# A change to a kernel

A Trainium2 kernel in raw Bass. Each change is traced through the code before it is run; then its result is given, and at the end why.

## The inputs

From the reference program:

~~~python
kernel_name = 'mk_adj_preln_d4_adj_r2_0ffb12'
~~~

The reference program's inputs, by name, type and shape:

~~~text
x: float32 [8, 2048, 128]
adj: float32 [2048, 2048]
L0_gnn_W: float32 [128, 128]
L1_gnn_W: float32 [128, 128]
L1_gnn_a: float32 [256, 1]
L2_gnn_Wg0: float32 [128, 128]
L2_gnn_bg0: float32 [128]
L2_gnn_Wg1: float32 [128, 128]
L2_gnn_bg1: float32 [128]
L2_gnn_Wih: float32 [4, 512, 128]
L2_gnn_Whh: float32 [4, 512, 128]
L2_gnn_bih: float32 [4, 512]
L2_gnn_bhh: float32 [4, 512]
L3_gnn_W1: float32 [256, 128]
L3_gnn_b1: float32 [256]
L3_gnn_g1: float32 [256]
L3_gnn_be1: float32 [256]
L3_gnn_W2: float32 [128, 256]
L3_gnn_b2: float32 [128]
L3_gnn_g2: float32 [128]
L3_gnn_be2: float32 [128]
~~~

## The kernel

This version passes the check below. Parts that the changes do not touch are left out, as marked.

~~~python
import concourse.bass as bass
from concourse import mybir
from contextlib import ExitStack
F32 = mybir.dt.float32
F32R = mybir.dt.float32r
U8 = mybir.dt.uint8
I32 = mybir.dt.int32
ALU = mybir.AluOpType
ACT = mybir.ActivationFunctionType
AX = mybir.AxisListType
P = 128
B, N, D = 8, 2048, 128
T = N // P
W = B * D
EPS = 1e-5
ALPHA = 0.2
# ... lines 17 to 19 left out
SPREAD = 40.0
CH = 4
CW = N // CH
RING = 4
class Tile:
    def __init__(self, off, i=None):
        self.off, self.i = off, i
    @property
    def n(self):
        return self.off if self.i is None else self.i * 2 + self.off
    @property
    def pair(self):
        return self.off // 2 if self.i is None else self.i + self.off // 2
    @property
    def par(self):
        return self.off % 2
    def __add__(self, k):
        return Tile(self.off + k, self.i)
    def __sub__(self, k):
        return Tile(self.off - k, self.i)
    def within(self, lo, hi):
        return self.i is not None or lo <= self.off < hi
# ... lines 42 to 49 left out
class Chain:
    def __init__(self, eng, sem, links):
        self.eng, self.sem, self.links = eng, sem, links
    def step(self, t):
        self.base, self.k = t * self.links, 0
    def link(self, ins):
        self.k += 1
        assert self.k <= self.links
        ins.then_inc(self.sem, 1)
        self.eng.wait_ge(self.sem, self.base + self.k)
def over(col, width):
    return col.unsqueeze(2).to_broadcast([col.shape[0], col.shape[1], width])
class Program:
    def __init__(self, nc, ctx):
        self.nc, self.ctx, self.live = nc, ctx, []
    def sem(self, name):
        self.live.append(self.nc.alloc_semaphore(name))
        return self.live[-1]
# ... lines 68 to 70 left out
            def _(pool):
                for sem in self.live:
                    pool.sem_clear(sem)
        for sem in self.live:
            self.nc.release_semaphore(sem)
        self.live = []
    def sems(self, name, n=2):
        return [self.sem(f"{name}{k}") for k in range(n)]
    def sb(self, ctx, name, shape, dt=F32):
        return ctx.enter_context(self.nc.sbuf_tensor(name, shape, dt))
    def ps(self, ctx, name, shape):
        return ctx.enter_context(self.nc.psum_tensor(name, shape, F32))
# ... lines 83 to 90 left out
        self.scale = prog.sb(ctx, f"{name}_scale", [P, blocks])
        self.shift = prog.sb(ctx, f"{name}_shift", [P, blocks])
        self.half = prog.sb(ctx, f"{name}_half", [P, blocks])
        self.own = prog.sem(f"{name}_own")
# ... lines 95 to 98 left out
    def vector(self, dve, t, x, later, part=None):
        lo, hi = part or (0, self.blocks)
        for b in range(lo, hi):
            last = dve.bn_stats(self.six[:, b], x[:, b])
        if hi < self.blocks:
            return
        chain = Chain(dve, self.own, 2)
        chain.step(t)
        chain.link(last)
        dve.memset(self.carrier[:, :], 0.0)
        for b in range(self.blocks):
            last = dve.bn_aggr(self.mv[:, b], self.six[:, b])
        chain.link(last)
        if later:
            dve.wait_ge(self.scaled, t)
        dve.tensor_scalar(self.minus_mean[:, :], self.mv[:, :, 0], -1.0, None, ALU.mult)
        dve.tensor_scalar(self.var_eps[:, :], self.mv[:, :, 1], EPS, None, ALU.add).then_inc(self.measured, 1)
# ... lines 116 to 126 left out
    def scalar(self, act, t, x, out, done, part=None):
        lo, hi = part or (0, self.blocks)
        if lo == 0:
            act.wait_ge(self.scaled, t + 1)
        for b in range(lo, hi):
            last = act.activation(out[:, b], x[:, b], ACT.Relu, bias=self.shift[:, b:b + 1],
                                  scale=self.scale[:, b:b + 1])
        if hi == self.blocks:
            last.then_inc(done, 1)
UPPER = [sum(T - k for k in range(t)) * P for t in range(T + 1)]
def degrees(prog, io, keep, up_d, lo_d, x_tiles, a_col, wc_t):
    nc = prog.nc
    XR = 3
    with ExitStack() as ctx:
# ... lines 141 to 147 left out
        scale = prog.sb(ctx, "d_scale", [P, T * B])
# ... lines 149 to 157 left out
        sem = lambda s: prog.sem(f"d_{s}")
# ... lines 159 to 161 left out
        measured, powered, own = sem("measured"), sem("powered"), sem("own")
# ... lines 163 to 165 left out
        GW = GT * B
        ident, ones = keep["ident"], keep["ones"]
        cut = lambda t: slice(UPPER[t], UPPER[t + 1])
        block = ctx.enter_context(nc.Block())
        @block.sync
        def _(sp):
            sp.dma_start(acol[:, :], a_col).then_inc(wa_in, 16)
            sp.dma_start(wct[:, :], wc_t).then_inc(wa_in, 16)
            for t in range(T):
                sp.dma_start(up[:, cut(t)], up_d[:, cut(t)]).then_inc(a_in[t], 16)
                sp.dma_start(lo[:, cut(t)], lo_d[:, cut(t)]).then_inc(a_in[t], 16)
                if t >= XR:
                    sp.wait_ge(stats_own, t - XR + 1)
                sp.dma_start(xt[:, t % XR], x_tiles[t]).then_inc(x_in[t % XR], 16)
        @block.gpsimd
        def _(pool):
            pool.memset(ident[:, :], 0.0).then_inc(set_up, 1)
            pool.memset(ones[:, :], 1.0).then_inc(set_up, 1)
            pool.wait_ge(set_up, 2)
            pool.affine_select(out=ident[:, :], in_=ident[:, :], compare_op=ALU.not_equal, fill=1.0,
                               base=0, pattern=[[-1, P]], channel_multiplier=1).then_inc(set_up, 1)
            pool.memset(keep["halves"][:, :], -0.5).then_inc(set_up, 1)
            pool.memset(half[:, :], -0.5).then_inc(set_up, 1)
            pool.wait_ge(set_up, 5)
            for g in range(GROUPS):
                pool.wait_ge(measured, g + 1)
                pool.tensor_tensor(scale[:, g * GW:(g + 1) * GW], var[:, g * GW:(g + 1) * GW],
                                   half[:, g * GW:(g + 1) * GW], ALU.pow).then_inc(powered, 1)
            pool.wait_ge(own, 4)
            pool.tensor_tensor(keep["dinv"][:, :], small[:, 1], keep["halves"][:, :], ALU.pow).then_inc(powered, 1)
        @block.scalar
        def _(act):
            for t in range(T):
                act.wait_ge(added, t + 1)
                act.activation(lo[:, cut(t)], up[:, cut(t)], ACT.Relu,
                               accum_out=sym[:, t:t + 1]).then_inc(relued, 1)
# ... lines 202 to 251 left out
        def _(pe):
            pe.wait_ge(wa_wide, 2)
            for k in range(2):
                pe.matmul(pw[:, k], wide_a[:, k], wct[:, :], start=True, stop=True).then_inc(wa_summed, 1)
            for t in range(T - 1):
                pe.wait_ge(relued, t + 1)
                for u in range(t + 1, T):
                    at = UPPER[t] + (u - t) * P
                    last = pe.matmul(pc[:, u:u + 1], lo[:, at:at + P], ones[:, 0:1], start=(t == 0 and u == 1),
                                     stop=(t == u - 1), skip_group_check=True)
            last.then_inc(columned, 1)
def laplacian(prog, io, keep, x_tiles, w_d):
    nc = prog.nc
    R = 3
    PIECES = CH * T
    with ExitStack() as ctx:
# ... lines 268 to 277 left out
        wsb = prog.sb(ctx, "l0_w", [P, D])
# ... lines 279 to 282 left out
        acc = prog.ps(ctx, "l0_acc", [P, B, CW])
        ident = keep["ident"]
        sem, sems = (lambda s: prog.sem(f"l0_{s}")), (lambda s, n: prog.sems(f"l0_{s}", n))
        raw_in, x_in, w_in = sems("raw_in", R), sems("x_in", 2), sem("w_in")
# ... lines 287 to 290 left out
        used, summed, copied, projected = sem("used"), sem("summed"), sems("copied", 2), sem("projected")
        relued, x_done, h_done, scored = sem("relued"), sem("x_done"), sem("h_done"), sem("scored")
        x_out, h_out = sems("x_out", CH), sem("h_out")
        own, deg_own, rs_turned, rs_copied, rs_out = sem("own"), sem("deg_own"), sem("rs_turned"), sem("rs_copied"), sem("rs_out")
        block = ctx.enter_context(nc.Block())
# ... lines 296 to 310 left out
        FINISH, ADD, NORMALISE, SCORE = 1, (2, 5, 8, 11), (3, 6, 9, 12), (4, 7, 10, 13)
# ... lines 312 to 423 left out
        def _(pool):
            ln.pool_setup(pool)
            for own_ln in ln_end:
                own_ln.pool_setup(pool)
            for t in range(T - CH):
                ln.pool(pool, t, h_done, t > 0)
            for own_ln in ln_end:
                own_ln.pool(pool, 0, h_done, False)
            pool.wait_ge(own, 3)
            pool.tensor_tensor(keep["dinv3"][:, :], keep["deg3"][:, :], keep["halves"][:, :], ALU.pow)
        @block.vector
        def _(dve):
            wa_own = Chain(dve, sem("wa_own"), 3)
            def add(gp):
# ... lines 438 to 446 left out
                if diagonal(gp):
                    at = s % CH * P
# ... lines 449 to 567 left out
def spread(prog, io, keep, name, jobs):
# ... lines 569 to 579 left out
    with ExitStack() as ctx:
# ... lines 581 to 589 left out
        row = prog.sb(ctx, n_("row"), [P, N])
        wsb = [prog.sb(ctx, n_(f"w{k}"), [P, j["w"].shape[1]]) for k, j in enumerate(jobs)]
# ... lines 592 to 594 left out
        acc = prog.ps(ctx, n_("acc"), [P, B, CW])
        ident = keep["ident"]
        sem, sems = (lambda s: prog.sem(n_(s))), (lambda s, n: prog.sems(n_(s), n))
        raw_in, h_in, w_in, row_in = sems("raw_in", RING), sems("h_in", 2), sem("w_in"), sem("row_in")
        fixed, a_high, a_low, used = sem("fixed"), sem("a_high"), sem("a_low"), sem("used")
# ... lines 600 to 603 left out
        block = ctx.enter_context(nc.Block())
# ... lines 605 to 622 left out
        def _(sp):
# ... lines 624 to 636 left out
            def weights():
# ... lines 638 to 678 left out
        def _(act):
# ... lines 680 to 686 left out
            def features(h):
# ... lines 688 to 692 left out
                act.activation(g_hi[:, h % T], hraw[:, h % 2], ACT.Relu if kind == "L2b" else ACT.Copy,
                               scale=sc).then_inc(g_high, 1)
# ... lines 695 to 719 left out
        def _(dve):
            def fix(gp):
                if gp < TOTAL and diagonal(gp):
                    at = gp % CH * P
# ... lines 724 to 789 left out
        def _(pe):
            def chunk(ch):
                n, c = chunks[ch]
                for s in range(T):
# ... lines 794 to 808 left out
                    if s < T - 1:
                        last.then_inc(used, 1)
            def project(ch):
                n, c = chunks[ch]
                kind = jobs[n]["kind"]
                for r in range(UNITS[kind]):
# ... lines 815 to 824 left out
                    else:
# ... lines 826 to 829 left out
                        last = pe.matmul(acc[:, b], wsb[n][:, k * P:(k + 1) * P], ut[:, b], start=True, stop=True)
                    last.then_inc(projected, 1)
            if deep:
                pe.transpose(acc[0:T, 0, 0:P], keep["dinv3"][:, :], ident[:, :]).then_inc(d_turned, 1)
            for ch in range(len(chunks)):
                chunk(ch)
                if ch == 0:
                    pe.wait_ge(w_in, w_loads)
                project(ch)
def attention(prog, io, keep, weights):
    nc = prog.nc
    with ExitStack() as ctx:
        mT = prog.sb(ctx, "c_mT", [P, T, N], U8)
        wsb = prog.sb(ctx, "c_w", [P, D])
        bounds = prog.sb(ctx, "c_bounds", [P, 3, B])
# ... lines 845 to 947 stand in the diff
    with ExitStack() as ctx:
        hb = prog.sb(ctx, "n_hb", [P, 2, T, D + 1])
        row = prog.sb(ctx, "n_row", [P, 2, N])
# ... lines 951 to 961 stand in the diff
        ident = keep["ident"]
        sem, sems = (lambda s: prog.sem(f"n_{s}")), (lambda s: prog.sems(f"n_{s}"))
# ... lines 964 to 993 stand in the diff
                    if b.within(2, B + 1):
                        store(b - 2)
                    if b.within(1, B + 1):
                        if b.within(2, B + 1):
                            sp.wait_ge(x_out, b.n * 16 - 16)
                        sp.dma_start(xt[:, :, :], batch_view(io["x1"])[b.n - 1]).then_inc(x_in, 16)
                batches(sp, slot)
                store(Tile(B - 1))
                sp.wait_ge(x_out, 16 * B)
# ... lines 1003 to 1019 stand in the diff
                    ln.scalar(act, b.n, xt[:, :, :], hn[:, :, :], h_done, blocks)
# ... lines 1021 to 1027 stand in the diff
                                   scale=cols[:, b.par, 2, j:j + 1]).then_inc(raised, 1)
                def slot(b):
# ... lines 1030 to 1035 stand in the diff
                            normalise(b - 1, NORMALISE[j])
# ... lines 1037 to 1042 stand in the diff
                        dve.wait_ge(raised, b.n * T - T)
                    dve.tensor_scalar(cols[:, b.par], factors[:, :, b.n, :], 1.0, None, ALU.mult)\
                       .then_inc(cols_set, 1)
                def mask(b, j):
# ... lines 1047 to 1053 stand in the diff
                    dve.scalar_tensor_tensor(pr[:, j % DEPTH].rearrange("p (c i) -> p c i", i=P),
                                             e[:, j % DEPTH].rearrange("p (c i) -> p c i", i=P),
# ... lines 1056 to 1073 stand in the diff
                    dve.wait_ge(projected, b.n * QUARTERS + q + 1)
                    xq = xt[:, QT * q:QT * q + QT]
                    dve.tensor_tensor(xq, pq[:, 1, :].rearrange("p (c j) -> p c j", j=D), xq, ALU.add)\
                       .then_inc(x_done, 1)
                columns(Tile(0))
                def slot(b):
# ... lines 1080 to 1085 stand in the diff
                            q = ADD.index(j)
                            add(b - 1, q)
                            dve.wait_ge(x_done, b.n * QUARTERS - QUARTERS + q + 1)
                            ln.vector(dve, b.n - 1, xt[:, :, :], b.within(2, B + 1), (QT * q, QT * q + QT))
                        if b.within(0, B - 1) and j == COLUMNS:
                            columns(b + 1)
# ... lines 1092 to 1100 stand in the diff
                    pe.wait_ge(masked, b.n * T + j + 1)
# ... lines 1102 to 1117 stand in the diff
                    if q or b.within(1, B):
                        pe.wait_ge(x_done, b.n * QUARTERS + q)
                    for c in range(QT):
                        last = pe.matmul(pq[:, 1, c * D:(c + 1) * D], ut[:, c], wsb[:, :], start=True, stop=True)
                    last.then_inc(projected, 1)
                def slot(b):
                    for j in range(T):
                        if b.within(0, B):
                            accumulate(b, j)
                        if b.within(1, B + 1) and j in TURN:
                            turn(b - 1, TURN.index(j))
                        if b.within(1, B + 1) and j in PROJECT:
                            project(b - 1, PROJECT.index(j))
                batches(pe, slot)
def attention_wide(prog, io, keep, shared):
    nc = prog.nc
    BANK = 3
    NBANK = -(-T // BANK)
    QUARTERS, QT = 4, T // 4
    TURN, PROJECT, COPY, ADD = ([k + 2 * q for q in range(QUARTERS)] for k in (2, 3, 4, 5))
    MEASURE, NORMALISE, MAXIMA, TURN_ROWS, COPY_ROWS = 12, {13: (0, 6), 14: (6, 11), 15: (11, 16)}, 8, 10, 11
    batch_view = lambda d: d.rearrange("t p b f -> b p t f")
    mT, wsb, bounds = shared["mT"], shared["wsb"], shared["bounds"]
    with ExitStack() as ctx:
        mrow = prog.sb(ctx, "c_mrow", [P, T, N], U8)
        hb = prog.sb(ctx, "c_hb", [P, 2, T, D + 1])
        s2row = prog.sb(ctx, "c_s2row", [P, N])
# ... lines 1145 to 1157 left out
        rec = prog.sb(ctx, "c_rec", [P, NBANK * BANK])
        acc = prog.ps(ctx, "c_acc", [P, NBANK, 512])
        pq = prog.ps(ctx, "c_pq", [P, 2, 512])
        ln = LayerNorm(prog, ctx, "cln", T)
        ident = keep["ident"]
        sem, sems = (lambda s: prog.sem(f"c_{s}")), (lambda s: prog.sems(f"c_{s}"))
        ones_set, mrow_set, adj_in = sem("ones_set"), sem("mrow_set"), sems("adj_in")
        h_in, row_in = sems("h_in"), sem("row_in")
        max_own, maxed = sem("max_own"), sem("maxed")
        r_turned, r_copied, r_out, r_in = sem("r_turned"), sem("r_copied"), sem("r_out"), sems("r_in")
        z_ready, exped, masked, used = sem("z_ready"), sem("exped"), sem("masked"), sem("used")
        rec_own, normed = sem("rec_own"), sem("normed")
        u_turned, ut_ready, projected = sem("u_turned"), sem("ut_ready"), sem("projected")
        x_in, x_done, x_out = sem("x_in"), sem("x_done"), sem("x_out")
        h_done, h_out = sem("h_done"), sem("h_out")
        block = ctx.enter_context(nc.Block())
# ... lines 1174 to 1176 left out
        def _(sp):
            with sp.If(wide_flag(sp, shared) == 1):
                def inputs(b):
                    if b.within(1, B):
                        sp.wait_ge(maxed, b.n * (T + 1))
                    sp.dma_start(s2row[:, :], io["s2row"].rearrange("(b t) j -> b (t j)", b=B)[b.n]
                                 .partition_broadcast(P)).then_inc(row_in, 16)
                    if b.within(2, B):
                        sp.wait_ge(used, b.n * T - T)
                    sp.dma_start(hb[:, b.par, :, 0:D], batch_view(io["h1"])[b.n]).then_inc(h_in[b.par], 16)
# ... lines 1187 to 1217 left out
        def _(pool):
            with pool.If(wide_flag(pool, shared) == 1):
                ln.pool_setup(pool)
                pool.memset(hb[:, :, :, D:D + 1], 1.0).then_inc(ones_set, 1)
                run_slots(pool, lambda b: ln.pool(pool, b.n, h_done, b.within(1, B)), B, 2, 2)
        @block.scalar
        def _(act):
            with act.If(wide_flag(act, shared) == 1):
# ... lines 1226 to 1230 left out
                def copy_rows(b):
                    act.wait_ge(r_turned, b.n + 1)
                    act.activation(rT[:, :], pq[0:2 * T, 0, 0:P], ACT.Copy).then_inc(r_copied, 1)
                def copy_turned(b, q):
                    act.wait_ge(u_turned, b.n * QUARTERS + q + 1)
                    act.activation(ut[:, :, :], pq[:, 0, :].rearrange("p (c j) -> p c j", j=P),
                                   ACT.Copy).then_inc(ut_ready, 1)
# ... lines 1238 to 1242 left out
                def slot(b):
                    for j in range(T):
                        if b.within(0, B):
# ... lines 1246 to 1248 left out
                            act.activation(e[:, j % 2], z[:, j % 2], ACT.Exp,
                                           bias=cols[:, b.par, 0, j:j + 1]).then_inc(exped, 1)
# ... lines 1251 to 1258 left out
        def _(dve):
            with dve.If(wide_flag(dve, shared) == 1):
                def maxima(b):
                    m, tmp, carrier = (mtmp[:, k] for k in range(3))
                    s1, s2 = keep["s1"][:, b.n, :], keep["s2"][:, b.n, :]
# ... lines 1264 to 1272 left out
                    dve.tensor_scalar(s2row[:, :], s2row[:, :], low[:, 0:1], None,
                                      ALU.subtract).then_inc(maxed, 1)
                    for t in range(T):
                        dve.wait_ge(maxed, b.n * (T + 1) + t + 1)
                        dve.memset(carrier[:, t:t + 1], 0.0)
                        dve.tensor_tensor_reduce(rows[:, b.par, t % 2], s2row[:, :], mrow[:, t], 1.0, 0.0,
                                                 ALU.mult, ALU.max, m[:, t:t + 1]).then_inc(maxed, 1)
                    dve.wait_ge(maxed, (b.n + 1) * (T + 1))
                    own.link(dve.scalar_tensor_tensor(tmp, m, low[:, 0:1], s1, ALU.add, ALU.add))
                    own.link(dve.scalar_tensor_tensor(m, tmp, ALPHA, tmp, ALU.mult, ALU.max))
                    dve.tensor_tensor(rcol[:, 0], s1, m, ALU.subtract)
                    own.link(dve.tensor_scalar(tmp, s1, ALPHA, None, ALU.mult))
                    own.link(dve.tensor_tensor(rcol[:, 1], tmp, m, ALU.subtract))
                def exponents(b, j):
                    if j == 0:
                        dve.wait_ge(r_in[b.par], b.pair * 32 + 32)
                    if j >= 2 or b.within(1, B):
                        dve.wait_ge(exped, b.n * T + j - 1)
                    dve.scalar_tensor_tensor(z[:, j % 2], rows[:, b.par, 1], cols[:, b.par, 1, j:j + 1],
# ... lines 1292 to 1298 stand in the diff
                    dve.tensor_tensor(pr[:, j % 2].rearrange("p (c i) -> p c i", i=P),
                                      e[:, j % 2].rearrange("p (c i) -> p c i", i=P),
                                      mT[:, j].rearrange("p (c i) -> p c i", i=P),
                                      ALU.mult).then_inc(masked, 1)
                def divide(b):
                    own = Chain(dve, rec_own, NBANK)
                    own.step(b.n)
                    dve.wait_ge(used, b.n * T + T)
                    for k in range(NBANK):
                        n = min(BANK, T - k * BANK)
                        a3 = acc[:, k, 0:n * (D + 1)].rearrange("p (c j) -> p c j", j=D + 1)
                        own.link(dve.reciprocal(rec[:, k * BANK:k * BANK + n], a3[:, :, D]))
                        dve.tensor_tensor(u[:, k * BANK:k * BANK + n], a3[:, :, 0:D],
                                          over(rec[:, k * BANK:k * BANK + n], D), ALU.mult).then_inc(normed, 1)
                def add(b, q):
                    if q == 0:
                        dve.wait_ge(x_in, b.n * 16 + 16)
                    dve.wait_ge(projected, b.n * QUARTERS + q + 1)
# ... lines 1317 to 1324 left out
                def slot(b):
                    for j in range(T):
# ... lines 1327 to 1338 left out
                        if b.within(1, B + 1) and j == MEASURE:
                            dve.wait_ge(x_done, b.n * QUARTERS)
# ... lines 1341 to 1345 left out
        def _(pe):
            with pe.If(wide_flag(pe, shared) == 1):
                pe.wait_ge(shared["w_in"], 16)
                pe.wait_ge(ones_set, 1)
                def turn_rows(b):
                    pe.wait_ge(max_own, b.n * 5 + 5)
                    pe.transpose(pq[0:2 * T, 0, 0:P], rcol[:, :, :].rearrange("p k t -> p (k t)"),
                                 ident[:, :]).then_inc(r_turned, 1)
                def accumulate(b, j):
                    if j == 0:
                        pe.wait_ge(h_in[b.par], b.pair * 16 + 16)
                        if b.within(1, B):
                            pe.wait_ge(normed, b.n * NBANK)
# ... lines 1359 to 1364 left out
                    last.then_inc(used, 1)
                def turn(b, q):
                    if q == 0:
                        pe.wait_ge(normed, (b.n + 1) * NBANK)
# ... lines 1369 to 1409 left out
    block = lambda s: RESIDUE_AT[s] * 512
# ... lines 1411 to 1431 left out
def recurrences(prog, io, keep, weights):
# ... lines 1433 to 1437 left out
    before = [sum(len(g) for g in gates[:k]) for k in range(NU + 1)]
    NG = before[NU]
    with ExitStack() as ctx:
# ... lines 1441 to 1444 left out
        pair = range(2)
# ... lines 1446 to 1460 left out
        ps = [prog.ps(ctx, f"r_ps{k}", [P, 4, 512]) for k in pair]
        ident = keep["ident"]
        ln = LayerNorm(prog, ctx, "rln", T)
        sem, sems = (lambda s: prog.sem(f"r_{s}")), (lambda s: prog.sems(f"r_{s}"))
        w_in, b_in, w_high, w_split = sem("w_in"), sem("b_in"), sem("w_high"), sem("w_split")
        b_ready = sem("b_ready")
        h_in, raw_high, raw_split = sems("h_in"), sems("raw_high"), sems("raw_split")
        summed, activated = sems("summed"), sems("activated")
        own, cell_ready, squashed = sems("own"), sems("cell_ready"), sems("squashed")
# ... lines 1470 to 1473 left out
        batch_view = lambda d: d.rearrange("t p b f -> b p t f")
# ... lines 1475 to 1477 left out
            def _(sp):
                for k, name in enumerate(("wih", "whh")):
                    sp.dma_start(hx[k][:, :].rearrange("p (l g) -> p l g", g=G4), weights[name]).then_inc(w_in, 16)
                for k, name in enumerate(("bih", "bhh")):
                    sp.dma_start(bias[:, k], weights[name]).then_inc(b_in, 16)
                for k in pair:
                    sp.dma_start(raw[k][:, :], io["hT"][k]).then_inc(h_in[k], 16)
            @block.scalar
            def _(act):
                act.wait_ge(w_in, 32)
                for k in range(2):
                    act.activation(w_hi[:, k].rearrange("p l g -> p (l g)"), hx[k][:, :], ACT.Copy).then_inc(w_high, 1)
                for k in pair:
                    act.wait_ge(h_in[k], 16)
                    act.activation(raw_hi[k][:, :], raw[k][:, :], ACT.Copy).then_inc(raw_high[k], 1)
            @block.vector
            def _(dve):
                dve.wait_ge(b_in, 32)
                dve.tensor_tensor(bias[:, 2], bias[:, 0], bias[:, 1], ALU.add).then_inc(b_ready, 1)
                for k in range(2):
                    dve.wait_ge(w_high, k + 1)
                    dve.tensor_tensor(w_lo[:, k].rearrange("p l g -> p (l g)"), hx[k][:, :],
                                      w_hi[:, k].rearrange("p l g -> p (l g)").bitcast(F32),
                                      ALU.subtract).then_inc(w_split, 1)
                for k in pair:
                    dve.wait_ge(raw_high[k], 1)
                    dve.tensor_tensor(raw_lo[k][:, :], raw[k][:, :], raw_hi[k][:, :].bitcast(F32),
                                      ALU.subtract).then_inc(raw_split[k], 1)
        block = ctx.enter_context(nc.Block())
# ... lines 1507 to 1512 left out
        NORMALISE = {**{5 + n: (0, part) for n, part in enumerate(PARTS)},
# ... lines 1514 to 1623 left out
        def _(dve):
            def update(i, n, k):
# ... lines 1626 to 1628 left out
                at = i * NG + before[n]
# ... lines 1630 to 1756 left out
        sem, sems = (lambda s: prog.sem(f"m_{s}")), (lambda s: prog.sems(f"m_{s}"))
        w_in, v_in, powered, aff_own = (sem(s) for s in ("w_in", "v_in", "powered", "aff_own"))
# ... lines 1759 to 1762 left out
        ident = keep["ident"]
        block = ctx.enter_context(nc.Block())
# ... lines 1765 to 1794 left out
        def _(pool):
            half = keep["halves"]
            for j in range(3):
                pool.wait_ge(aff_own, 6 * j + 2)
                pool.tensor_tensor(var[:, j:j + 1], var[:, j:j + 1], half[:, 0:1], ALU.pow).then_inc(powered, 1)
# ... lines 1800 to 1865 left out
        prog = Program(nc, ctx)
        io = {"rows": rows, "pieces": adjT}
# ... lines 1868 to 1870 left out
        io["mT"] = nc.dram_tensor("mT", [T, P, N], U8).ap()
# ... lines 1872 to 1874 left out
        io["s2row"] = nc.dram_tensor("s2row", [B * T, P], F32).ap()
        io["erow"] = nc.dram_tensor("erow", [B * T, P], F32).ap()
        io["rrow"] = nc.dram_tensor("rrow", [2 * T, P], F32).ap()
        keep = {k: prog.sb(ctx, f"k_{k}", s) for k, s in dict(
            ident=[P, P], ones=[P, 2], halves=[P, T], rs=[P, T], rsT=[P, P], dinv=[P, T], nhd=[P, T], dia=[P, T], ndeg2=[P, T],
            gscale=[P, T, B], gshift=[P, T, B],
            deg3=[P, T], dinv3=[P, T], wa=[P, 2, D], s1=[P, B, T], s2=[P, B, T], bn1=[P, 2, 2 * T, 6]).items()}
# ... lines 1882 to 1888 left out
        recurrences(prog, io, keep, dict(wih=wih, whh=whh, bih=bih, bhh=bhh))
        spread(prog, io, keep, "l3", [dict(kind="L3", h=io["h3"], w=w1)])
        perceptron(prog, io, keep, dict(w2=w2, vec=vec), out)
# ... lines 1892 to 1934 left out
~~~

## The check

Each version is built for the chip and then run in the instruction-level simulator with its race detector on. The run must end, and the outputs must be finite and agree with the reference within bounds. A version can fail by a data race, a semaphore race, a deadlock, NaN or inf, wrong values, a read of memory that it has not written, or a refusal by the build. The simulator fills memory that was never written with NaN and refuses most reads of bytes that still belong to an earlier tile.

## Change 1, to the kernel above

~~~diff
--- before.py
+++ after.py
@@ -845,103 +845,113 @@
         is_wide = prog.sb(ctx, "c_is_wide", [P, 1], I32)
         factors = prog.sb(ctx, "c_factors", [P, 3, B, T])
         w_in, mT_in = prog.sem("c_w_in"), prog.sem("c_mT_in")
-        shared = dict(mT=mT, wsb=wsb, bounds=bounds, is_wide=is_wide, factors=factors, mT_in=mT_in, w_in=w_in)
-        attention_ranges(prog, io, keep, weights, shared)
+        shared = dict(mT=mT, wsb=wsb, bounds=bounds, is_wide=is_wide, factors=factors, mT_in=mT_in, w_in=w_in,
+                      weights=weights)
         attention_near(prog, io, keep, shared)
         attention_wide(prog, io, keep, shared)
-def attention_ranges(prog, io, keep, weights, shared):
-    nc = prog.nc
+def attention_ranges(prog, ctx, io, keep, shared, acc, row):
     bounds, factors = shared["bounds"], shared["factors"]
-    with ExitStack() as ctx:
-        ends = prog.sb(ctx, "g_ends", [P, 2, B])
-        ends_T = prog.sb(ctx, "g_ends_T", [2 * B, 1])
-        apart = prog.sb(ctx, "g_apart", [2 * B, 2 * B])
-        ones = prog.sb(ctx, "g_ones", [2 * B, P])
-        s2T = prog.sb(ctx, "g_s2T", [P, P])
-        dist = prog.sb(ctx, "g_dist", [P, 2, B, T])
-        erow = prog.sb(ctx, "g_erow", [P, 2, B, T])
-        wide = prog.sb(ctx, "g_wide", [P, 1])
-        ps = prog.ps(ctx, "g_ps", [P, 3, 512])
-        names = ("s2_turned", "s2_copied", "ends_own", "ends_turned", "ones_set", "spread", "known", "drawn",
-                 "e_ready", "e_turned", "e_copied", "stored")
-        s = {k: prog.sem(f"g_{k}") for k in names}
-        s1, s2 = keep["s1"], keep["s2"]
-        ident = keep["ident"]
-        block = ctx.enter_context(nc.Block())
-        @block.sync
-        def _(sp):
-            sp.dma_start(shared["wsb"][:, :], weights).then_inc(shared["w_in"], 16)
-            sp.wait_ge(s["s2_copied"], 1)
-            sp.dma_start(io["s2row"], s2T[:, :]).then_inc(s["stored"], 16)
-            sp.wait_ge(s["e_copied"], 1)
-            sp.dma_start(io["erow"], erow[:, 1].rearrange("p b t -> p (b t)")).then_inc(s["stored"], 16)
-            sp.wait_ge(s["stored"], 32)
-        @block.gpsimd
-        def _(pool):
-            pool.memset(ones[:, :], 1.0).then_inc(s["ones_set"], 1)
-        @block.scalar
-        def _(act):
-            for t in range(T):
-                act.dma_start(shared["mT"][:, t], io["mT"][t]).then_inc(shared["mT_in"], 16)
-            act.wait_ge(s["s2_turned"], 1)
-            act.activation(s2T[:, :], ps[:, 0, 0:P], ACT.Copy).then_inc(s["s2_copied"], 1)
-            act.wait_ge(s["drawn"], 3)
-            act.activation(erow[:, 0], dist[:, 0], ACT.Exp).then_inc(s["e_ready"], 1)
-            act.activation(factors[:, 0], dist[:, 1], ACT.Exp).then_inc(s["e_ready"], 1)
-            act.activation(factors[:, 2], dist[:, 1], ACT.Exp, scale=ALPHA)
-            act.wait_ge(s["e_turned"], 1)
-            act.activation(erow[:, 1].rearrange("p b t -> p (b t)"), ps[:, 0, 0:P],
-                           ACT.Copy).then_inc(s["e_copied"], 1)
-        @block.tensor
-        def _(pe):
-            pe.transpose(ps[:, 0, 0:P], s2[:, :, :].rearrange("p b t -> p (b t)"),
-                         ident[:, :]).then_inc(s["s2_turned"], 1)
-            pe.wait_ge(s["ends_own"], 3)
-            pe.transpose(ps[0:2 * B, 1, 0:P], ends[:, :, :].rearrange("p k b -> p (k b)"),
-                         ident[:, :]).then_inc(s["ends_turned"], 1)
-            pe.wait_ge(s["ones_set"], 1)
-            pe.wait_ge(s["ends_own"], 5)
-            pe.matmul(ps[:, 2, 0:2 * B], ones[:, :], apart[:, :], start=True, stop=True).then_inc(s["spread"], 1)
-            pe.wait_ge(s["e_ready"], 1)
-            pe.wait_ge(s["s2_copied"], 1)
-            pe.transpose(ps[:, 0, 0:P], erow[:, 0].rearrange("p b t -> p (b t)"),
-                         ident[:, :]).then_inc(s["e_turned"], 1)
-        @block.vector
-        def _(dve):
-            own = s["ends_own"]
-            dve.tensor_reduce(ends[:, 0], s2[:, :, :], AX.X, ALU.max).then_inc(own, 1)
-            dve.tensor_reduce(ends[:, 1], s2[:, :, :], AX.X, ALU.min).then_inc(own, 1)
-            dve.wait_ge(own, 2)
-            dve.tensor_scalar(ends[:, 1], ends[:, 1], -1.0, None, ALU.mult).then_inc(own, 1)
-            dve.wait_ge(s["ends_turned"], 1)
-            dve.tensor_reduce(ends_T[:, :], ps[0:2 * B, 1, 0:P], AX.X, ALU.max).then_inc(own, 1)
-            dve.wait_ge(own, 4)
-            dve.tensor_scalar(apart[:, :], ident[0:2 * B, 0:2 * B], ends_T[:, 0:1], None, ALU.mult).then_inc(own, 1)
-            dve.wait_ge(s["spread"], 1)
-            dve.tensor_scalar(bounds[:, 0], ps[:, 2, 0:B], 1.0, None, ALU.mult).then_inc(s["known"], 1)
-            dve.tensor_scalar(bounds[:, 1], ps[:, 2, B:2 * B], -1.0, None, ALU.mult).then_inc(s["known"], 1)
-            dve.wait_ge(s["known"], 2)
-            dve.tensor_tensor(dist[:, 0], s1[:, :, :], over(bounds[:, 0], T), ALU.add).then_inc(s["drawn"], 1)
-            dve.tensor_tensor(dist[:, 1], s2[:, :, :], over(bounds[:, 0], T), ALU.subtract).then_inc(s["drawn"], 1)
-            dve.wait_ge(s["drawn"], 2)
-            dve.tensor_scalar(dist[:, 0], dist[:, 0], 0.0, ALPHA - 1.0, ALU.max, ALU.mult).then_inc(s["drawn"], 1)
-            dve.tensor_tensor(bounds[:, 2], bounds[:, 0], bounds[:, 1], ALU.subtract).then_inc(s["known"], 1)
-            dve.wait_ge(s["known"], 3)
-            dve.tensor_reduce(wide[:, :], bounds[:, 2], AX.X, ALU.max).then_inc(s["known"], 1)
-            dve.wait_ge(s["known"], 4)
-            dve.tensor_scalar(shared["is_wide"][:, :], wide[:, :], SPREAD, None, ALU.is_gt)
-            dve.wait_ge(s["e_ready"], 2)
-            dve.tensor_scalar(factors[:, 1], factors[:, 0], -1.0, None, ALU.mult)
+    ends = prog.sb(ctx, "g_ends", [P, 2, B])
+    ends_T = prog.sb(ctx, "g_ends_T", [2 * B, 1])
+    apart = prog.sb(ctx, "g_apart", [2 * B, 2 * B])
+    ones = prog.sb(ctx, "g_ones", [2 * B, P])
+    s2T = prog.sb(ctx, "g_s2T", [P, P])
+    dist = prog.sb(ctx, "g_dist", [P, 2, B, T])
+    erow = prog.sb(ctx, "g_erow", [P, 2, B, T])
+    wide = prog.sb(ctx, "g_wide", [P, 1])
+    ps = acc
+    select = prog.sb(ctx, "g_select", [P, T, P])
+    names = ("s2_turned", "s2_copied", "ends_own", "ends_turned", "ones_set", "spread", "known", "drawn",
+             "e_ready", "e_turned", "e_copied", "stored", "flagged",
+             "selected", "row_spread", "row_ready")
+    s = {k: prog.sem(f"g_{k}") for k in names}
+    s1, s2 = keep["s1"], keep["s2"]
+    ident = keep["ident"]
+    def sync(sp):
+        sp.dma_start(shared["mT"][:, :, :], io["mT"].rearrange("t p n -> p t n")).then_inc(shared["mT_in"], 16)
+        sp.dma_start(shared["wsb"][:, :], shared["weights"]).then_inc(shared["w_in"], 16)
+        sp.wait_ge(s["s2_copied"], 1)
+        sp.dma_start(io["s2row"], s2T[:, :]).then_inc(s["stored"], 16)
+        sp.wait_ge(s["e_copied"], 1)
+        sp.dma_start(io["erow"], erow[:, 1].rearrange("p b t -> p (b t)")).then_inc(s["stored"], 16)
+        sp.wait_ge(s["stored"], 32)
+    def gpsimd(pool):
+        pool.memset(ones[:, :], 1.0).then_inc(s["ones_set"], 1)
+    def scalar(act):
+        act.wait_ge(s["s2_turned"], 1)
+        act.activation(s2T[:, :], ps[:, 0, 0:P], ACT.Copy).then_inc(s["s2_copied"], 1)
+        act.wait_ge(s["drawn"], 3)
+        act.activation(erow[:, 0], dist[:, 0], ACT.Exp).then_inc(s["e_ready"], 1)
+        act.activation(factors[:, 0], dist[:, 1], ACT.Exp).then_inc(s["e_ready"], 1)
+        act.activation(factors[:, 2], dist[:, 1], ACT.Exp, scale=ALPHA)
+        act.wait_ge(s["e_turned"], 1)
+        act.activation(erow[:, 1].rearrange("p b t -> p (b t)"), ps[:, 0, 0:P],
+                       ACT.Copy).then_inc(s["e_copied"], 1)
+        act.wait_ge(s["row_spread"], 1)
+        act.activation(row[:, 0, 0:N // 2].rearrange("p (a n) -> p a n", n=512), acc[:, 2:4], ACT.Copy)\
+           .then_inc(s["row_ready"], 1)
+    def tensor(pe):
+        pe.transpose(ps[:, 0, 0:P], s2[:, :, :].rearrange("p b t -> p (b t)"),
+                     ident[:, :]).then_inc(s["s2_turned"], 1)
+        pe.wait_ge(s["ends_own"], 3)
+        pe.transpose(ps[0:2 * B, 1, 0:P], ends[:, :, :].rearrange("p k b -> p (k b)"),
+                     ident[:, :]).then_inc(s["ends_turned"], 1)
+        pe.wait_ge(s["ones_set"], 1)
+        pe.wait_ge(s["ends_own"], 5)
+        pe.matmul(ps[:, 2, 0:2 * B], ones[:, :], apart[:, :], start=True, stop=True).then_inc(s["spread"], 1)
+        pe.wait_ge(s["e_ready"], 1)
+        pe.wait_ge(s["s2_copied"], 1)
+        pe.transpose(ps[:, 0, 0:P], erow[:, 0].rearrange("p b t -> p (b t)"),
+                     ident[:, :]).then_inc(s["e_turned"], 1)
+        pe.wait_ge(s["selected"], 1)
+        pe.wait_ge(s["e_copied"], 1)
+        for t in range(T):
+            last = pe.matmul(acc[:, 2 + t // 4, t % 4 * P:(t % 4 + 1) * P], select[:, t],
+                             erow[:, 1].rearrange("p b t -> p (b t)"), start=True, stop=True)
+            if t == T // 2 - 1:
+                last.then_inc(s["row_spread"], 1)
+        last.then_inc(s["row_spread"], 1)
+    def vector(dve):
+        own = s["ends_own"]
+        dve.tensor_reduce(ends[:, 0], s2[:, :, :], AX.X, ALU.max).then_inc(own, 1)
+        dve.tensor_reduce(ends[:, 1], s2[:, :, :], AX.X, ALU.min).then_inc(own, 1)
+        dve.wait_ge(own, 2)
+        dve.tensor_scalar(ends[:, 1], ends[:, 1], -1.0, None, ALU.mult).then_inc(own, 1)
+        dve.wait_ge(s["ends_turned"], 1)
+        dve.tensor_reduce(ends_T[:, :], ps[0:2 * B, 1, 0:P], AX.X, ALU.max).then_inc(own, 1)
+        dve.wait_ge(own, 4)
+        dve.tensor_scalar(apart[:, :], ident[0:2 * B, 0:2 * B], ends_T[:, 0:1], None, ALU.mult).then_inc(own, 1)
+        dve.wait_ge(s["spread"], 1)
+        dve.tensor_scalar(bounds[:, 0], ps[:, 2, 0:B], 1.0, None, ALU.mult).then_inc(s["known"], 1)
+        dve.tensor_scalar(bounds[:, 1], ps[:, 2, B:2 * B], -1.0, None, ALU.mult).then_inc(s["known"], 1)
+        dve.wait_ge(s["known"], 2)
+        dve.tensor_tensor(dist[:, 0], s1[:, :, :], over(bounds[:, 0], T), ALU.add).then_inc(s["drawn"], 1)
+        dve.tensor_tensor(dist[:, 1], s2[:, :, :], over(bounds[:, 0], T), ALU.subtract).then_inc(s["drawn"], 1)
+        dve.wait_ge(s["drawn"], 2)
+        dve.tensor_scalar(dist[:, 0], dist[:, 0], 0.0, ALPHA - 1.0, ALU.max, ALU.mult).then_inc(s["drawn"], 1)
+        dve.tensor_tensor(bounds[:, 2], bounds[:, 0], bounds[:, 1], ALU.subtract).then_inc(s["known"], 1)
+        dve.wait_ge(s["known"], 3)
+        dve.tensor_reduce(wide[:, :], bounds[:, 2], AX.X, ALU.max).then_inc(s["known"], 1)
+        dve.wait_ge(s["known"], 4)
+        dve.tensor_scalar(shared["is_wide"][:, :], wide[:, :], SPREAD, None, ALU.is_gt).then_inc(s["flagged"], 1)
+        dve.tensor_copy(select[:, :, :], ident[:, 0:T].unsqueeze(2).to_broadcast([P, T, P])).then_inc(s["selected"], 1)
+        dve.wait_ge(s["e_ready"], 2)
+        dve.tensor_scalar(factors[:, 1], factors[:, 0], -1.0, None, ALU.mult)
+        dve.wait_ge(s["row_spread"], 2)
+        dve.tensor_copy(row[:, 0, N // 2:N].rearrange("p (a n) -> p a n", n=512), acc[:, 4:6])\
+           .then_inc(s["row_ready"], 1)
+    return s, dict(sync=sync, gpsimd=gpsimd, scalar=scalar, vector=vector, tensor=tensor)
 def wide_flag(eng, shared):
     return eng.value_load(shared["is_wide"][0:1, 0:1], min_val=0, max_val=1)
 def attention_near(prog, io, keep, shared):
     nc = prog.nc
     BANK = 3
     NBANK = -(-T // BANK)
+    HALF_BANKS = NBANK // 2
     DEPTH = 4
     QUARTERS, QT = 4, T // 4
-    TURN, PROJECT, ADD, COPY = ([k + 2 * q for q in range(QUARTERS)] for k in (1, 2, 4, 4))
-    DIVIDE, COLUMNS = 2, 8
+    TURN, PROJECT, ADD, COPY = ([k + 2 * q for q in range(QUARTERS)] for k in (2, 3, 5, 4))
+    TAKE, DIVIDE, COLUMNS = 0, 2, 8
     NORMALISE = {13: (0, 6), 14: (6, 11), 15: (11, 16)}
     batch_view = lambda d: d.rearrange("t p b f -> b p t f")
     mT, factors, wsb = shared["mT"], shared["factors"], shared["wsb"]
@@ -951,11 +961,12 @@
         cols = prog.sb(ctx, "n_cols", [P, 2, 3, T])
         e = prog.sb(ctx, "n_e", [P, DEPTH, N])
         pr = prog.sb(ctx, "n_p", [P, DEPTH, N])
-        u = prog.sb(ctx, "n_u", [P, T, D])
+        u = prog.sb(ctx, "n_u", [P, NBANK, BANK * (D + 1)])
         ut = prog.sb(ctx, "n_ut", [P, QT, P])
         xt = prog.sb(ctx, "n_xt", [P, T, D])
         hn = prog.sb(ctx, "n_hn", [P, T, D])
         rec = prog.sb(ctx, "n_rec", [P, NBANK * BANK])
+        u_of = lambda t: u[:, t // BANK, t % BANK * (D + 1):t % BANK * (D + 1) + D]
         acc = prog.ps(ctx, "n_acc", [P, NBANK, 512])
         pq = prog.ps(ctx, "n_pq", [P, 2, 512])
         ln = LayerNorm(prog, ctx, "nln", T)
@@ -964,30 +975,35 @@
         ones_set, cols_set = sem("ones_set"), sem("cols_set")
         h_in, r_in = sems("h_in"), sems("r_in")
         raised, masked, used = sem("raised"), sem("masked"), sem("used")
-        rec_own, normed = sem("rec_own"), sem("normed")
+        rec_own, normed, taken = sem("rec_own"), sem("normed"), sems("taken")
         u_turned, ut_ready, projected = sem("u_turned"), sem("ut_ready"), sem("projected")
         x_in, x_done, x_out = sem("x_in"), sem("x_done"), sem("x_out")
         h_done, h_out = sem("h_done"), sem("h_out")
+        g, ranges = attention_ranges(prog, ctx, io, keep, shared, acc, row)
         block = ctx.enter_context(nc.Block())
         def batches(eng, slot):
             run_slots(eng, slot, B + 1, 2, 3)
         @block.sync
         def _(sp):
+            sp.dma_start(hb[:, 0, :, 0:D], batch_view(io["h1"])[0]).then_inc(h_in[0], 16)
+            ranges["sync"](sp)
+            sp.wait_ge(g["flagged"], 1)
             with sp.If(wide_flag(sp, shared) == 0):
                 def inputs(b):
                     if b.within(2, B):
                         sp.wait_ge(raised, b.n * T - T)
-                    sp.dma_start(row[:, b.par], io["erow"].rearrange("(b t) j -> b (t j)", b=B)[b.n]
-                                 .partition_broadcast(P)).then_inc(r_in[b.par], 16)
+                    if b.within(1, B):
+                        sp.dma_start(row[:, b.par], io["erow"].rearrange("(b t) j -> b (t j)", b=B)[b.n]
+                                     .partition_broadcast(P)).then_inc(r_in[b.par], 16)
                     if b.within(2, B):
                         sp.wait_ge(used, b.n * T - T)
-                    sp.dma_start(hb[:, b.par, :, 0:D], batch_view(io["h1"])[b.n]).then_inc(h_in[b.par], 16)
+                    if b.within(1, B):
+                        sp.dma_start(hb[:, b.par, :, 0:D], batch_view(io["h1"])[b.n]).then_inc(h_in[b.par], 16)
                 def store(b):
                     sp.wait_ge(x_done, b.n * QUARTERS + QUARTERS)
                     sp.dma_start(batch_view(io["x2"])[b.n], xt[:, :, :]).then_inc(x_out, 16)
                     sp.wait_ge(h_done, b.n + 1)
                     sp.dma_start(batch_view(io["h2"])[b.n], hn[:, :, :]).then_inc(h_out, 16)
-                inputs(Tile(0))
                 def slot(b):
                     if b.within(0, B - 1):
                         inputs(b + 1)
@@ -1003,17 +1019,28 @@
                 sp.wait_ge(h_out, 16 * B)
         @block.gpsimd
         def _(pool):
+            ranges["gpsimd"](pool)
+            pool.wait_ge(g["flagged"], 1)
             with pool.If(wide_flag(pool, shared) == 0):
                 ln.pool_setup(pool)
                 pool.memset(hb[:, :, :, D:D + 1], 1.0).then_inc(ones_set, 1)
                 run_slots(pool, lambda b: ln.pool(pool, b.n, h_done, b.within(1, B)), B, 2, 2)
         @block.scalar
         def _(act):
+            ranges["scalar"](act)
+            act.wait_ge(g["flagged"], 1)
             with act.If(wide_flag(act, shared) == 0):
                 def copy_turned(b, q):
                     act.wait_ge(u_turned, b.n * QUARTERS + q + 1)
                     act.activation(ut[:, :, :], pq[:, 0, :].rearrange("p (c j) -> p c j", j=P),
                                    ACT.Copy).then_inc(ut_ready, 1)
+                def take(b):
+                    act.wait_ge(used, b.n * T + T)
+                    if b.within(1, B):
+                        act.wait_ge(u_turned, b.n * QUARTERS)
+                    for k in range(1, NBANK, 2):
+                        n = min(BANK, T - k * BANK) * (D + 1)
+                        act.activation(u[:, k, 0:n], acc[:, k, 0:n], ACT.Copy).then_inc(taken[1], 1)
                 def normalise(b, blocks):
                     if blocks[0] == 0 and b.within(1, B):
                         act.wait_ge(h_out, b.n * 16)
@@ -1021,7 +1048,10 @@
                 def raise_over(b, j):
                     if j == 0:
                         act.wait_ge(cols_set, b.n + 1)
-                        act.wait_ge(r_in[b.par], b.pair * 16 + 16)
+                        if b.within(1, B):
+                            act.wait_ge(r_in[b.par], b.pair * 16 + 16 * b.par)
+                        else:
+                            act.wait_ge(g["row_ready"], 2)
                     if j >= DEPTH or b.within(1, B):
                         act.wait_ge(masked, b.n * T + j - DEPTH + 1)
                     act.activation(e[:, j % DEPTH], row[:, b.par], ACT.Relu, bias=cols[:, b.par, 1, j:j + 1],
@@ -1030,6 +1060,8 @@
                     for j in range(T):
                         if b.within(0, B):
                             raise_over(b, j)
+                        if b.within(1, B + 1) and j == TAKE:
+                            take(b - 1)
                         if b.within(1, B + 1) and j in COPY:
                             copy_turned(b - 1, COPY.index(j))
                         if b.within(1, B + 1) and j in NORMALISE:
@@ -1037,6 +1069,8 @@
                 batches(act, slot)
         @block.vector
         def _(dve):
+            ranges["vector"](dve)
+            dve.wait_ge(g["flagged"], 1)
             with dve.If(wide_flag(dve, shared) == 0):
                 def columns(b):
                     if b.within(2, B):
@@ -1047,7 +1081,7 @@
                     if j == 0:
                         dve.wait_ge(cols_set, b.n + 1)
                         if b.i is None and b.off == 0:
-                            dve.wait_ge(shared["mT_in"], 16 * T)
+                            dve.wait_ge(shared["mT_in"], 16)
                     if j >= DEPTH or b.within(1, B):
                         dve.wait_ge(used, b.n * T + j - DEPTH + 1)
                     dve.wait_ge(raised, b.n * T + j + 1)
@@ -1056,18 +1090,24 @@
                                              cols[:, b.par, 0, j:j + 1],
                                              mT[:, j].rearrange("p (c i) -> p c i", i=P),
                                              ALU.add, ALU.mult).then_inc(masked, 1)
+                def take(b):
+                    dve.wait_ge(used, b.n * T + T)
+                    if b.within(1, B):
+                        dve.wait_ge(u_turned, b.n * QUARTERS)
+                    for k in range(0, NBANK, 2):
+                        n = min(BANK, T - k * BANK) * (D + 1)
+                        dve.tensor_copy(u[:, k, 0:n], acc[:, k, 0:n]).then_inc(taken[0], 1)
                 def divide(b):
-                    own = Chain(dve, rec_own, NBANK)
+                    own = Chain(dve, rec_own, 1)
                     own.step(b.n)
-                    dve.wait_ge(used, b.n * T + T)
-                    for k in range(NBANK):
-                        n = min(BANK, T - k * BANK)
-                        if k == 0 and b.within(1, B):
-                            dve.wait_ge(u_turned, b.n * QUARTERS)
-                        a3 = acc[:, k, 0:n * (D + 1)].rearrange("p (c j) -> p c j", j=D + 1)
-                        own.link(dve.reciprocal(rec[:, k * BANK:k * BANK + n], a3[:, :, D]))
-                        dve.tensor_tensor(u[:, k * BANK:k * BANK + n], a3[:, :, 0:D],
-                                          over(rec[:, k * BANK:k * BANK + n], D), ALU.mult).then_inc(normed, 1)
+                    for k in range(2):
+                        dve.wait_ge(taken[k], b.n * HALF_BANKS + HALF_BANKS)
+                    u4 = u[:, :, :].rearrange("p k (c j) -> p (k c) j", j=D + 1)
+                    own.link(dve.reciprocal(rec[:, 0:T], u4[:, 0:T, D]))
+                    for q in range(QUARTERS):
+                        at = slice(QT * q, QT * q + QT)
+                        dve.tensor_tensor(u4[:, at, 0:D], u4[:, at, 0:D], over(rec[:, at], D),
+                                          ALU.mult).then_inc(normed, 1)
                 def add(b, q):
                     if q == 0:
                         dve.wait_ge(x_in, b.n * 16 + 16)
@@ -1080,6 +1120,8 @@
                     for j in range(T):
                         if b.within(0, B):
                             mask(b, j)
+                        if b.within(1, B + 1) and j == TAKE:
+                            take(b - 1)
                         if b.within(1, B + 1) and j == DIVIDE:
                             divide(b - 1)
                         if b.within(1, B + 1) and j in ADD:
@@ -1092,9 +1134,12 @@
                 batches(dve, slot)
         @block.tensor
         def _(pe):
+            ranges["tensor"](pe)
+            pe.wait_ge(g["flagged"], 1)
             with pe.If(wide_flag(pe, shared) == 0):
                 pe.wait_ge(shared["w_in"], 16)
                 pe.wait_ge(ones_set, 1)
+                pe.wait_ge(g["row_ready"], 2)
                 def accumulate(b, j):
                     if j == 0:
                         pe.wait_ge(h_in[b.par], b.pair * 16 + 16)
@@ -1102,16 +1147,15 @@
                     for t in range(T):
                         k, o = t // BANK, (t % BANK) * (D + 1)
                         if j == 0 and o == 0 and b.within(1, B):
-                            pe.wait_ge(normed, (b.n - 1) * NBANK + k + 1)
+                            pe.wait_ge(taken[k % 2], (b.n - 1) * HALF_BANKS + k // 2 + 1)
                         last = pe.matmul(acc[:, k, o:o + D + 1], pr[:, j % DEPTH, t * P:(t + 1) * P],
                                          hb[:, b.par, j], start=(j == 0 and o == 0), stop=(j == T - 1),
                                          skip_group_check=True)
                     last.then_inc(used, 1)
                 def turn(b, q):
-                    if q == 0:
-                        pe.wait_ge(normed, (b.n + 1) * NBANK)
+                    pe.wait_ge(normed, b.n * QUARTERS + q + 1)
                     for c in range(QT):
-                        last = pe.transpose(pq[:, 0, c * P:(c + 1) * P], u[:, QT * q + c], ident[:, :])
+                        last = pe.transpose(pq[:, 0, c * P:(c + 1) * P], u_of(QT * q + c), ident[:, :])
                     last.then_inc(u_turned, 1)
                 def project(b, q):
                     pe.wait_ge(ut_ready, b.n * QUARTERS + q + 1)
@@ -1292,7 +1336,7 @@
                                              rows[:, b.par, 0], ALU.add, ALU.max).then_inc(z_ready, 1)
                 def mask(b, j):
                     if j == 0 and b.off == 0 and b.i is None:
-                        dve.wait_ge(shared["mT_in"], 16 * T)
+                        dve.wait_ge(shared["mT_in"], 16)
                     dve.wait_ge(exped, b.n * T + j + 1)
                     if j >= 2 or b.within(1, B):
                         dve.wait_ge(used, b.n * T + j - 1)
~~~

### Trace

1. The diff in order.
   - `attention`: `shared` gains `weights`; the separate `attention_ranges` call goes, and with it its own Block and stack.
   - `attention_ranges`: takes `acc` and `row`, adds `select`, `flagged`, `selected`, `row_spread`, `row_ready`, and returns per-engine functions. mT becomes one DMA.
   - `attention_near` constants: HALF_BANKS, TAKE, and shifted TURN, PROJECT, ADD.
   - Buffers: `u` becomes [P, 6, 387]; `u_of`; `taken[0..1]`.
   - Sync: early `hb` load; batch 0 skipped in `inputs`.
   - Pool, ACT, DVE, PE: range function, `flagged` wait, then the If.
   - ACT and DVE: `take`; `r_in` counts; `mT_in` 16.
   - DVE `divide`: one reciprocal, four in-place multiplies.
   - PE: `row_ready`, `taken`, and per-quarter `normed` waits.
   - `attention_wide`: `mT_in` 16.

2. Space. NBANK = 6, so `acc` takes 6 banks and `pq` 2, which is 8 of 8; ranges now borrows `acc`. In SBUF the large tiles (mT 32 KiB, e 32, pr 32, hb 16, row 16, u 9, xt 8, hn 8, select 8) come to about 161 KiB, with small tiles besides, against about 208 KiB usable. Growth is about 13 KiB, so space is not in question.

3. Is the batch 0 row right? `select[:, t]` holds `ident[:, t]` broadcast over 128 columns, so the matmul gives out[m, j] = erow1[t, j]. Partition t with t < 16 is batch 0. Block t lands in bank 2 + t//4, columns t%4*128. ACT copies banks 2 and 3 into row[0:1024], DVE copies banks 4 and 5 into row[1024:2048]. The values match the DRAM broadcast that was replaced.

4. Bank ordering in the ranges. Bank 2 first holds `spread`. DVE reads it, waits `known` 2, and only later increments `selected`, which PE awaits before writing bank 2 again. Bank 0 is guarded by `s2_copied` and `e_copied`, bank 1 by `ends_own` 5. `row_spread` is 1 after t = 7, when PE has moved to banks 4 and 5, so ACT reads 2 and 3 alone. The near accumulation begins after `row_ready` 2, which needs both copies. That closes the borrowed PSUM.

5. Semaphore counts. `row_ready` has two incrementers, but both waits ask for 2, the total. `r_in[0]` gets loads for b = 2, 4, 6: b = 2 waits 1*16 + 0 = 16, b = 4 waits 32. `r_in[1]`: b = 1 waits 16, b = 3 waits 32. `h_in[0]` still counts batch 0 from the early DMA. `taken[0]` gets 3 per batch (k = 0, 2, 4) and `taken[1]` 3 (k = 1, 3, 5); PE for b = 1, k = 5 waits `taken[1]` >= 3. `mT_in` is 16 from one DMA. These agree.

6. New `divide`. `u4` merges 6 by 3 blocks at stride 129, so blocks 0 to 15 are contiguous; block 15 is bank 5, c = 0, which `take` fills with n = 129. DVE waits both `taken` at 3(b+1), so the ACT banks and its own are complete. `rec` is linked before use. Column D is not overwritten. Quarter q transposes after `normed` 4b + q + 1. The next `take`, that of batch b + 1, waits `u_turned` 4(b + 1). This holds.

7. Could the schedule lock? At slot b, ACT does `raise_over(b,0)` then `take(b-1)`, which waits `used` 16b, the end of batch b-1. That needs only earlier masks. PE `accumulate(b,0)` waits the takes. `project` q0 at j = 3 needs ACT's copy at j = 4, after `raise_over(b,4)`, which needs mask(b,0) only. `project` q1 at j = 5 needs the add at DVE j = 5, after mask(b,5), which needs `used` of (b,1) among batch b. The last trip, project q3 at j = 9, needs ACT j = 10, which needs mask(b,6). No cycle appears.

8. Removed block: which waits went with it? The old Block ended between the range work and `attention_near`, so anything left without an increment was ordered there. Two writes carry no increment: ACT's `factors[:, 2]` and DVE's `dve.tensor_scalar(factors[:, 1], factors[:, 0], -1.0, None, ALU.mult)`. `is_wide` received `flagged`.

9. `factors[:, 2]`: does DVE see it? ACT issues it before the `e_copied` activation. The Trainium skill's PSUM page calls ScalarE's queue strict FIFO, and the kernel already uses a last increment to cover earlier ACT writes (LayerNorm's `last.then_inc(done, 1)`). PE awaits `e_copied`, and DVE awaits `row_spread` 2 from PE. That chain closes the ACT write.

10. `factors[:, 1]`: who orders it before `columns(Tile(0))`? After the write DVE runs `wait_ge(row_spread, 2)`, `tensor_copy(row...)`, `wait_ge(flagged, 1)`, the flag load, the If, then `tensor_scalar(cols[:, b.par], factors[:, :, b.n, :], ...)`. That read spans index 1 of `factors`. `row_spread` comes from PE work that depends on `erow` and `select`, not on this write. `flagged` was incremented earlier on DVE itself. `row_ready` is not awaited by DVE here. So no semaphore wait covers the write's completion.

11. Does being on one engine suffice? The Trainium skill's VectorE page warns that the DRAIN does not make a same-engine read-after-write safe and that a semaphore is what compilers use; it also says one intervening DVE op removes the stale read in its measurements, and the `tensor_copy` of `row` is such an op. Hence values would likely be right. The race check is about ordering, however: the code waits on its own semaphores at such points, as with `known` 3 before reading `bounds[:, 2]`, and `drawn` 2 before reading `dist[:, 0]` even though the write of `dist[:, 1]` intervenes. Whether the flag load or the branch orders DVE is not shown.

12. Other removed ordering. SP awaits `stored` 32 before reading `erow` from DRAM. `row[:, 0]` is reloaded for b = 2 after `raised` 16. If the wide path ran, the early `hb` load would have no printed waiter before the buffer is freed, but which path the inputs take is not printed.

13. Weighing: counts, banks and values close. The open place is the DVE write of `factors[:, 1]` read by `columns(Tile(0))` with no completion wait since the Block boundary went. It is met on every near run, so a data race is the likely forecast; a pass would rest on the intervening copy or the branch counting as order.

Verdict before the run: it fails with a data race (chance of passing: 35 in 100).

### Result

The version failed with a data race.

~~~text
RaceCondition: Single-core race (core 0)
READ(c_factors) without proper synchronization with prior op WRITE(c_factors) which is DVE instruction #1096, but this READ is only synchronized with DVE instructions through #1095.
Prior Instruction I-6114 : DVE TensorScalarPtr wait:S[g_e_ready]>=2 out=[dt.float32@c_factors_set+128:[[384, 128], [1, 128]]] in=[dt.float32@c_factors_set:[[384, 128], [1, 128]], -1] op0=AluOpType.mult reverse0=False op1=AluOpType.bypass reverse1=False apply_transpose=False is_tensor_scalar_addr=False is_scalar_tensor_tensor=False is_tensor_tensor_scan=False negate_second_output=False 
Current Instruction I-6129 : DVE TensorScalarPtr out=[dt.float32@n_cols_set:[[96, 128], [1, 48]]] in=[dt.float32@c_factors_set:[[384, 128], [128, 3], [1, 16]], 1] op0=AluOpType.mult reverse0=False op1=AluOpType.bypass reverse1=False apply_transpose=False is_tensor_scalar_addr=False is_scalar_tensor_tensor=False is_tensor_tensor_scan=False negate_second_output=False  update:S[n_cols_set]++1
~~~

## Trying a fix

Step 10 found it: #1096 (I-6114) is the `factors[:, 1]` write and I-6129 the read in `columns(Tile(0))`. Coverage through #1095 is likely the `selected` copy, reached through `row_spread`. The write needs its own completion wait; the DVE-only `known`, at 4, can supply it.

~~~diff
--- before.py
+++ after.py
@@ -937,5 +937,6 @@
         dve.tensor_copy(select[:, :, :], ident[:, 0:T].unsqueeze(2).to_broadcast([P, T, P])).then_inc(s["selected"], 1)
         dve.wait_ge(s["e_ready"], 2)
-        dve.tensor_scalar(factors[:, 1], factors[:, 0], -1.0, None, ALU.mult)
+        dve.tensor_scalar(factors[:, 1], factors[:, 0], -1.0, None, ALU.mult).then_inc(s["known"], 1)
+        dve.wait_ge(s["known"], 5)
         dve.wait_ge(s["row_spread"], 2)
         dve.tensor_copy(row[:, 0, N // 2:N].rearrange("p (a n) -> p a n", n=512), acc[:, 4:6])\
~~~

`known` receives four increments before this write, all on DVE, so the fifth is the write's own and the wait for 5 covers every later read. No other engine waits on `known`, and the write depends only on `e_ready` 2, so no cycle arises. ACT's `factors[:, 2]` is already covered through `e_copied` and `row_spread`. The remaining risk is a later fault in `take`, `divide` or the left-out lines that this early stop hid. Chance of passing: 80 in 100.

The patched version passed the check.

The pass confirms that a counted completion of the `factors[:, 1]` write, awaited on DVE, was all the check lacked; the patched version was not run on a chip. The patch cures the fault and keeps the merge. It gives up only DVE moving on while that write finishes. A `row_ready` 2 wait after the `row` copy, which DVE issues later, would also do. The early `hb` load still lacks a printed waiter on the wide path.

## Why change 1 failed

The deciding rule behind the checker's message: after a compute write, even when both run on one engine, a reader must be ordered by a wait, directly or through other engines, on the increment of the write or of a later compute instruction of the writing engine, or by an explicit drain or a Block's end between the two. Before the change, the end of the separate `attention_ranges` Block lay between the write and `attention_near`, so no increment was needed.

On a chip harm is not expected (not run): the Trainium skill's VectorE page measured that one intervening DVE op removes the stale read, and the `row` copy intervenes. That is a measurement, not a guarantee.

The trace in hindsight. Steps 8 and 10 decided it. One number is off. Step 2's "Growth is about 13 KiB" recounts as 1096 (`u`) + 8192 (`select`) + 3208 (range tensors now kept alive) = 12,496 bytes, about 12 KiB, without padding; the conclusion stands. The result settles step 11's doubt: neither the intervening copy nor the flag load and branch counts as order for the checker. Step 9's chain for `factors[:, 2]` is borne out, since the patched version passes with that write left as it was. Step 12's early `hb` load on the wide path rests on unprinted inputs; the patched version leaves it as it is, and no message names it.

To carry over. When a change merges a setup Block into the Block that consumes its results, list every access that only the Block's end ordered before a later use of the same bytes, whether or not it carries an increment, same-engine writes included, and find the wait that now orders that use.
